# A change to a kernel

A Trainium2 kernel in raw Bass. Each change is traced through the code before it is run; then its result is given, and at the end why.

## The inputs

From the reference program:

~~~python
kernel_name = 'mk_adj_preln_d1_adj_r2_a31870'
_drawn_inputs = setup_inputs
def setup_inputs(seed: int=0):
    np.random.seed(seed)
    _w = jnp.asarray
    def _rec_inputs():
        import jax
        import jax.numpy as jnp
        _gk = jax.random.key(seed)
        x = -0.001547 + 1.001 * jax.random.normal(jax.random.fold_in(_gk, 1), (1354, 64), jnp.float32)
        _w = (1.0 + jnp.arange(1354, dtype=jnp.float32)) ** (-0.5)
        _w = _w / _w.mean()
        _pij = jnp.clip(0.0118168 * _w[:, None] * _w[None, :], 0.0, 1.0)
        _a = jax.random.uniform(jax.random.fold_in(_gk, 2), (1354, 1354)) < _pij
        _a = jnp.logical_or(_a, jnp.eye(1354, dtype=bool))
        _af = _a.astype(jnp.float32)
        _af = _af * jax.random.uniform(jax.random.fold_in(_gk, 3), (1354, 1354), jnp.float32, 0.05, 1)
        adj = _af
        return (x, adj)
    x, adj = _rec_inputs()
    def _L0_gnn_setup():
        import jax, jax.numpy as jnp
        import numpy as np
        def _laplacian(A):
            d = jnp.sum(A, axis=-1)
            dinv = 1.0 / jnp.sqrt(d)
            return A * dinv[:, None] * dinv[None, :]
        def _poly(A, theta):
            t = jax.nn.sigmoid(theta)
            N = A.shape[-1]
            P = jnp.eye(N, dtype=A.dtype)
            seg = P
            for i in range(theta.shape[0]):
                seg = seg @ A
                P = P + seg * t[i]
            return P
        key = jax.random.key(seed)
        k1, k2, k3, k4 = jax.random.split(key, 4)
        N, DIN, DOUT, K_CHEB = (2048, 64, 64, 2)
        return {'x': jax.random.normal(k1, (N, DIN), dtype=jnp.float32), 'A': jax.random.uniform(k2, (N, N), dtype=jnp.float32), 'theta': jax.random.normal(k3, (K_CHEB,), dtype=jnp.float32), 'W': jax.random.normal(k4, (DOUT, DIN), dtype=jnp.float32) / np.float32(np.sqrt(DIN)), 'b': jnp.zeros((DOUT,), dtype=jnp.float32), 'k': 4}
    _L0_gnn_all = _L0_gnn_setup()
    _L0_gnn_in = {k: v for k, v in _L0_gnn_all.items() if k in ('theta', 'W', 'b')}
    del _L0_gnn_all
    return {'x': x, 'adj': adj, 'L0_gnn_theta': _L0_gnn_in['theta'], 'L0_gnn_W': _L0_gnn_in['W'], 'L0_gnn_b': _L0_gnn_in['b']}
def setup_inputs(seed=0):
    import zlib
    import numpy as np
    out = dict(_drawn_inputs(seed))
    spreads = {'L0_gnn_b': (0.0, 0.1)}
    factors = {'L0_gnn_theta': 64.0}
    for name, (base, spread) in spreads.items():
        noise = np.random.default_rng([zlib.crc32(name.encode()), seed]).standard_normal(out[name].shape)
        drawn = base * np.exp(spread * noise) if base else spread * noise
        out[name] = jnp.asarray(drawn.astype(out[name].dtype))
    for name, factor in factors.items():
        out[name] = (out[name] * factor).astype(out[name].dtype)
    return out
~~~

## The kernel

This version passes the check below. Parts that the changes do not touch are left out, as marked.

~~~python
from contextlib import ExitStack
import concourse.bass as bass
from concourse import mybir
def poly_graph_kernel(nc, x, adj, theta, W, b, out):
    f32, f32r, bf16, u32 = mybir.dt.float32, mybir.dt.float32r, mybir.dt.bfloat16, mybir.dt.uint32
    ALU, ACT, AX = mybir.AluOpType, mybir.ActivationFunctionType, mybir.AxisListType
    P = 128
    N, F = x.shape
    FULL = N // P
    NT = FULL + 1
    LAST = N - FULL * P
    NP = NT * P
    KEEP = 4
    EPS = 1e-5
    CH = [(c, min(c + 512, N)) for c in range(0, N, 512)]
    BLK = [range(c, min(c + 4, NT)) for c in range(0, NT, 4)]
    NC = len(BLK)
    RING = 3
    XR = 3
    HEAD = 2
    def rows(k):
        return P if k < FULL else LAST
    ctx = ExitStack()
    with ctx:
        def sb(name, shape, dt=f32):
            return ctx.enter_context(nc.sbuf_tensor(name, shape, dt))
        def sem(name):
            return ctx.enter_context(nc.semaphore(name))
        A_hi = sb("A_hi", [P, NT, N], f32r)
        A_lo = sb("A_lo", [P, NT, N], f32r)
        L_hi = sb("L_hi", [P, 2, NP], f32r)
        L_lo = sb("L_lo", [P, 2, NP], f32r)
        LT = sb("LT", [P, NP])
        row_stage = sb("row_stage", [P, 2, N])
        stream = sb("stream", [P, RING, N])
        prod = sb("prod", [P, XR, N])
# ... lines 37 to 42 stand in the diff
        W_sb = sb("W_sb", [F, F])
        WT_sb = sb("WT_sb", [F, F])
        b_bc = sb("b_bc", [P, F])
        th = sb("th", [P, 2])
        t = sb("t", [P, 2])
        vec32 = sb("vec32", [P, 32])
        vec32T = sb("vec32T", [P, 32])
        deg = sb("deg", [P, NT])
        rdeg = sb("rdeg", [P, NT])
        s = sb("s", [P, NT])
        D = sb("D", [P, NT])
        yv = sb("yv", [P, NT])
        zv = sb("zv", [P, NT])
        deg2 = sb("deg2", [P, NT])
        w = sb("w", [P, NT])
        diag = sb("diag", [P, NT])
        c_col = sb("c_col", [P, NT])
        tmp = sb("tmp", [P, NT])
        mean = sb("mean", [P, NT])
        rstd = sb("rstd", [P, NT])
        top = sb("top", [P, 8])
        top2 = sb("top2", [P, 16])
# ... lines 65 to 92 stand in the diff
        deg_ready, rdeg_ready, s_ready = sem("deg_ready"), sem("rdeg_ready"), sem("s_ready")
# ... lines 94 to 100 stand in the diff
        rs_in, rs_sqrt, rs_step = sem("rs_in"), sem("rs_sqrt"), sem("rs_step")
        vec_col, vec_turned, vec_stored, vec_in = sem("vec_col"), sem("vec_turned"), sem("vec_stored"), sem("vec_in")
        mv_done = sem("mv_done")
        V_scaled, V_ready, top_ready, index_ready, weight_ready = (
            sem("V_scaled"), sem("V_ready"), sem("top_ready"), sem("index_ready"), sem("weight_ready"))
# ... lines 106 to 112 stand in the diff
        block = ctx.enter_context(nc.Block())
        @block.sync
        def _(sp):
            def load_stage(m):
                sp.dma_start(row_stage[0:rows(m), m % 2, :],
                             adj[m * P:m * P + rows(m), :]).then_inc(stage_in[m % 2], 16)
            def load_stream(n):
                k = streamed[n]
                if n >= RING:
                    old = n - RING
                    if old < MV1:
                        sp.wait_ge(lo_ready, streamed[old] + 1)
                    else:
                        sp.wait_ge(mv_done, old - MV1 + 1)
                sp.dma_start(stream[0:rows(k), n % RING, :],
                             adj[k * P:k * P + rows(k), :]).then_inc(stream_in[n % RING], 16)
            def broadcast_vector(v):
                sp.wait_ge(vec_turned, v + 1)
                for q in range(4):
                    sp.dma_start(vec_cells[q], vec32T[32 * q:32 * q + NT, :]).then_inc(vec_stored, 16)
                sp.wait_ge(vec_stored, 64 * (v + 1))
# ... lines 134 to 163 stand in the diff
            load_stage(FULL)
            sp.wait_ge(term_added, KEEP * FULL)
            sp.dma_start(out[0:FULL * P, :].rearrange("(k p) f -> p k f", p=P),
                         y_out[:, 0:FULL, :]).then_inc(out_stored, 16)
            sp.wait_ge(term_added, KEEP * NT)
            sp.dma_start(out[FULL * P:N, :], y_out[0:LAST, FULL, :]).then_inc(out_stored, 16)
            sp.wait_ge(out_stored, 32)
        @block.gpsimd
        def _(pool):
            nc.gpsimd.memset(y_out[:, FULL, :], 0.0).then_inc(x_padded, 1)
            nc.gpsimd.memset(ident[:, :], 0.0).then_inc(ident_zero, 1)
# ... lines 175 to 184 stand in the diff
                pool.sem_inc(gather_begun, 1)
                for j in range(KEEP):
                    nc.gpsimd.indirect_dma_start(
                        gathered[:, j, :], None, g_dram[:, :],
                        bass.IndirectOffsetOnAxis(ap=index[:, j:j + 1], axis=0)).then_inc(gather_in, 16)
            pool.wait_ge(index_ready, NT)
            for j in range(KEEP):
                nc.gpsimd.indirect_dma_start(
                    gathered[0:LAST, j, :], None, g_dram[:, :],
# ... lines 194 to 211 stand in the diff
                    src = row_stage[:, k, :]
                else:
                    n = k - HEAD
                    act.wait_ge(stream_in[n % RING], 16 * (n // RING + 1))
                    src = stream[0:rows(k), n % RING, :]
                if k:
# ... lines 218 to 281 stand in the diff
        def _(dve):
            v = nc.vector
            def rsqrt_newton(dst, src, step_sem, base):
                v.reciprocal(dst, dst).then_inc(step_sem, 1)
                dve.wait_ge(step_sem, base + 1)
                v.tensor_tensor(tmp[:, :], dst, dst, ALU.mult).then_inc(step_sem, 1)
                dve.wait_ge(step_sem, base + 2)
                v.tensor_tensor(tmp[:, :], tmp[:, :], src, ALU.mult).then_inc(step_sem, 1)
                dve.wait_ge(step_sem, base + 3)
                v.tensor_scalar(tmp[:, :], tmp[:, :], -0.5, 1.5, ALU.mult, ALU.add).then_inc(step_sem, 1)
                dve.wait_ge(step_sem, base + 4)
                v.tensor_tensor(dst, dst, tmp[:, :], ALU.mult).then_inc(step_sem, 1)
                dve.wait_ge(step_sem, base + 5)
# ... lines 295 to 300 stand in the diff
            dve.wait_ge(t_part, 1)
            v.reciprocal(t[:, :], t[:, :]).then_inc(t_ready, 1)
# ... lines 303 to 384 stand in the diff
                        dve.wait_ge(mv_done, NT * n + k)
                    v.tensor_tensor_reduce(out=V[0:rows(k), 0:N], in0=stream[0:rows(k), i % RING, :],
# ... lines 387 to 409 stand in the diff
            dve.wait_ge(rs_step, 14)
            v.tensor_tensor(diag[:, :], c_col[:, :], deg[:, :], ALU.mult).then_inc(rs_step, 1)
            turn_vector(2, c_col[:, :])
            dve.wait_ge(rs_step, 15)
            dve.wait_ge(vec_in, 48)
            def add_terms(r):
                dve.wait_ge(gather_in, 16 * KEEP * (r + 1))
                nr = P if not isinstance(r, int) else rows(r)
                yr = y_out[0:nr, :, :].rearrange("p k f -> p (k f)")[:, bass.ds(r * F, F)]
                for j in range(KEEP):
                    if j:
                        dve.wait_ge(term_added, KEEP * r + j)
                    v.scalar_tensor_tensor(yr, gathered[0:nr, j, :], weight[0:nr, j:j + 1], yr,
                                           ALU.mult, ALU.add).then_inc(term_added, 1)
            def rank(r, slot, previous=True):
                dve.wait_ge(U_copied, r + 1)
                v.tensor_tensor(V[:, 0:N], prod_flat[:, bass.ds(slot * N, N)], vec_bc[:, :],
                                ALU.mult).then_inc(V_scaled, 1)
                dve.wait_ge(V_scaled, r + 1)
                v.scalar_tensor_tensor(V[:, bass.ds(r * P, P)], ident[:, :], diag[:, bass.ds(r, 1)],
                                       V[:, bass.ds(r * P, P)], ALU.mult, ALU.add).then_inc(V_ready, 1)
                dve.wait_ge(V_ready, r + 1)
                if previous:
                    add_terms(r - 1)
                v.max(top[:, :], V[:, 0:N]).then_inc(top_ready, 1)
                dve.wait_ge(top_ready, r + 1)
                if previous:
                    dve.wait_ge(term_added, KEEP * r)
                v.tensor_scalar(weight[:, :], top[:, 0:KEEP], c_col[:, bass.ds(r, 1)], None,
                                ALU.mult).then_inc(weight_ready, 1)
                v.max_index(index[:, :], top[:, :], V[:, 0:N]).then_inc(index_ready, 1)
# ... lines 441 to 453 stand in the diff
                v.tensor_tensor(V[0:LAST, c0:c1], U[r % 2][0:LAST, c0:c1], vec_bc[0:LAST, c0:c1],
                                ALU.mult).then_inc(V_scaled, 1)
                if n == 0:
                    add_terms(r - 1)
                if n == 1:
                    dve.wait_ge(V_scaled, r + 2)
                    v.max(top2[0:LAST, 0:8], V[0:LAST, 0:c1]).then_inc(top_ready, 1)
            dve.wait_ge(V_scaled, r + 3)
            v.scalar_tensor_tensor(V[0:LAST, r * P:N], ident[0:LAST, 0:LAST], diag[0:LAST, r:r + 1],
                                   V[0:LAST, r * P:N], ALU.mult, ALU.add).then_inc(V_ready, 1)
            dve.wait_ge(V_ready, r + 1)
            v.max(top2[0:LAST, 8:16], V[0:LAST, CH[-1][0]:N]).then_inc(top_ready, 1)
            dve.wait_ge(top_ready, r + 2)
            v.max(top[0:LAST, :], top2[0:LAST, :]).then_inc(top_ready, 1)
            dve.wait_ge(top_ready, r + 3)
            v.max_index(index[0:LAST, :], top[0:LAST, :], V[0:LAST, 0:N]).then_inc(index_ready, 1)
            v.tensor_scalar(weight[0:LAST, :], top[0:LAST, 0:KEEP], c_col[0:LAST, r:r + 1], None,
                            ALU.mult).then_inc(weight_ready, 1)
# ... lines 472 to 474 left out
        def _(pe):
            mm = nc.tensor
            def transpose_bank(m_slot, c, bank):
                for k in BLK[c]:
                    ins = mm.transpose(T[0:rows(k), bank, (k % 4) * P:(k % 4 + 1) * P],
                                       row_stage[:, m_slot, k * P:k * P + rows(k)], ident[:, :])
                return ins
            def three_passes(p, k, c0, c1, cols):
                kr = rows(k)
                o = U[p][0:cols, c0:c1]
                hi = L_hi[0:kr, p, k * P:k * P + cols]
                lo = L_lo[0:kr, p, k * P:k * P + cols]
                mm.matmul(o, lo, A_hi[0:kr, k, c0:c1], start=(k == 0), stop=False)
                mm.matmul(o, hi, A_lo[0:kr, k, c0:c1], start=False, stop=False)
# ... lines 489 to 543 stand in the diff
                    ins = three_passes(m % 2, k, c0, c1, LAST)
                ins.then_inc(tail_chunk, 1)
_INS = ["x", "adj", "L0_gnn_theta", "L0_gnn_W", "L0_gnn_b"]
def kernel(**inputs):
    import numpy as _np
    import concourse.bacc as _bacc
    from concourse import mybir as _mybir
    from concourse.bass_utils import run_bass_kernel_spmd as _run
    nc = _bacc.Bacc("TRN2", target_bir_lowering=False, num_devices=1)
    arrays, args = {}, []
# ... lines 554 to 561 left out
~~~

## The check

Each version is built for the chip and then run in the instruction-level simulator with its race detector on. The run must end, and the outputs must be finite and agree with the reference within bounds. A version can fail by a data race, a semaphore race, a deadlock, NaN or inf, wrong values, a read of memory that it has not written, or a refusal by the build. The simulator fills memory that was never written with NaN and refuses most reads of bytes that still belong to an earlier tile.

## Change 1, to the kernel above

~~~diff
--- before.py
+++ after.py
@@ -37,6 +37,7 @@
         V = sb("V", [P, NP])
         vec_bc = sb("vec_bc", [P, N])
         y_out = sb("y_out", [P, NT, F])
+        h = sb("h", [P, NT, F])
         ident = sb("ident", [P, P])
         t0_ident = sb("t0_ident", [P, P])
         gathered = sb("gathered", [P, KEEP, F])
@@ -65,28 +66,28 @@
         weight = sb("weight", [P, KEEP])
         index = sb("index", [P, 8], u32)
         xc = V[:, 0:NT * F].rearrange("p (k f) -> p k f", f=F)
-        h = V[:, NT * F:2 * NT * F].rearrange("p (k f) -> p k f", f=F)
         prod_flat = prod[:, :, :].rearrange("p a n -> p (a n)")
-        hT = prod_flat[0:F, 0:NP]
-        g_sb = prod_flat[:, NP:NP + NT * F].rearrange("p (k f) -> p k f", f=F)
+        hT = prod[0:F, 2, :]
         act_junk = prod[:, 2, :]
         head_LT = LT[:, 0:8 * P].rearrange("p (a m q) -> p a m q", m=2, q=P)
         U = [ctx.enter_context(nc.psum_tensor(f"U{i}", [P, 3 * 512], f32)) for i in range(2)]
         T = ctx.enter_context(nc.psum_tensor("T", [P, 2, 512], f32))
-        hT_ps = U[0][0:F, 0:NP]
-        WT_ps = U[1][0:F, 1024:1024 + F]
+        hT_ps = U[1][0:F, 0:N]
+        WT_ps = U[1][0:F, 3 * 512 - F:3 * 512]
         g_ps = U[1][:, 0:NT * F].rearrange("p (k f) -> p k f", f=F)
         g_dram = nc.dram_tensor("g_scratch", [N, F], f32).ap()
         vec_dram = nc.dram_tensor("vec_scratch", [NP], f32).ap()
         vec_cells = vec_dram.rearrange("(k b q) -> b k q", b=4, q=32)
         stage_in = [sem(f"stage_in{i}") for i in range(2)]
         stream_in = [sem(f"stream_in{i}") for i in range(RING)]
-        x_in, small_in = sem("x_in"), sem("small_in")
+        x_in, theta_in, small_in = sem("x_in"), sem("theta_in"), sem("small_in")
         x_padded = sem("x_padded")
         ident_zero, ident_ready = sem("ident_zero"), sem("ident_ready")
         cleared = sem("cleared")
         th_exp, t_part, t_ready, t0i_ready = sem("th_exp"), sem("t_part"), sem("t_ready"), sem("t0i_ready")
-        ln_step, ln_sqrt_in, ln_sqrt, h_ready = sem("ln_step"), sem("ln_sqrt_in"), sem("ln_sqrt"), sem("h_ready")
+        ln_sum, ln_mean, ln_step, ln_centered = sem("ln_sum"), sem("ln_mean"), sem("ln_step"), sem("ln_centered")
+        ln_var, ln_sqrt_in, ln_sqrt, ln_newton, ln_rstd, h_ready = (
+            sem("ln_var"), sem("ln_sqrt_in"), sem("ln_sqrt"), sem("ln_newton"), sem("ln_rstd"), sem("h_ready"))
         hT_made, hT_copied, g_made, g_copied, g_stored = (
             sem("hT_made"), sem("hT_copied"), sem("g_made"), sem("g_copied"), sem("g_stored"))
         xb_ready = sem("xb_ready")
@@ -94,7 +95,6 @@
         hi_ready, lo_ready = sem("hi_ready"), sem("lo_ready")
         T_made, T_used = sem("T_made"), sem("T_used")
         hd_scaled, hd_diag, hd_Lhi, hd_Llo = sem("hd_scaled"), sem("hd_diag"), sem("hd_Lhi"), sem("hd_Llo")
-        LT_cleared = sem("LT_cleared")
         LT_scaled, LT_ready, Lhi_ready, Llo_ready = (
             sem("LT_scaled"), sem("LT_ready"), sem("Lhi_ready"), sem("Llo_ready"))
         U_done, U_copied, tail_chunk = sem("U_done"), sem("U_copied"), sem("tail_chunk")
@@ -106,7 +106,7 @@
         gather_begun, gather_in, term_added = sem("gather_begun"), sem("gather_in"), sem("term_added")
         out_stored = sem("out_stored")
         def T_count(m, c):
-            return 3 * m + c - 2
+            return 3 * m + c - 1
         streamed = list(range(HEAD, NT)) + list(range(NT)) * 2
         MV1 = NT - HEAD
         MV2 = MV1 + NT
@@ -134,30 +134,28 @@
                 sp.dma_start(vec_bc[:, :], vec_dram[0:N].partition_broadcast(P)).then_inc(vec_in, 16)
             load_stage(0)
             load_stage(1)
-            for n in range(MV1):
+            for n in range(MV1 + 1):
                 load_stream(n)
-            for n in range(MV1, MV1 + RING):
-                load_stream(n)
-            broadcast_vector(0)
             sp.wait_ge(lo_ready, HEAD)
-            sp.wait_ge(T_made, NC)
+            sp.wait_ge(T_made, NC + 1)
             load_stage(2)
             load_stage(3)
-            for n in range(MV1 + RING, MV2 + RING):
+            broadcast_vector(0)
+            for n in range(MV1 + 1, MV2 + RING):
                 load_stream(n)
-                if n == MV2:
+                if n == MV1 + 5:
                     sp.wait_ge(T_made, T_count(2, NC - 1))
                     load_stage(4)
+                if n == MV1 + 8:
+                    sp.wait_ge(T_made, T_count(3, NC - 1))
+                    load_stage(5)
             broadcast_vector(1)
             for n in range(MV2 + RING, len(streamed)):
                 load_stream(n)
-                if n == MV2 + RING + 2:
-                    sp.wait_ge(T_made, T_count(3, NC - 1))
-                    load_stage(5)
             broadcast_vector(2)
             with sp.Fori(3, FULL // 2) as pair:
                 for i in range(2):
-                    sp.wait_ge(T_made, 6 * pair + 3 * (i - 2))
+                    sp.wait_ge(T_made, 6 * pair + (3 * i - 5))
                     sp.dma_start(row_stage[:, i, :],
                                  adj[bass.ds((2 * pair + i) * P, P), :]).then_inc(stage_in[i], 16)
             sp.wait_ge(T_made, T_count(FULL - 2, NC - 1))
@@ -175,10 +173,24 @@
             pool.wait_ge(ident_zero, 1)
             nc.gpsimd.affine_select(out=ident[:, :], in_=ident[:, :], compare_op=ALU.not_equal, fill=1.0,
                                     base=0, pattern=[[-1, P]], channel_multiplier=1).then_inc(ident_ready, 1)
+            pool.wait_ge(x_in, 32)
+            mean_bc = mean[:, :].unsqueeze(2).to_broadcast([P, NT, F])
+            rstd_bc = rstd[:, :].unsqueeze(2).to_broadcast([P, NT, F])
+            pool.wait_ge(ln_mean, 1)
+            nc.gpsimd.tensor_tensor(xc, y_out[:, :, :], mean_bc, ALU.subtract).then_inc(ln_step, 1)
+            pool.wait_ge(ln_step, 1)
+            nc.gpsimd.tensor_tensor(h[:, :, :], xc, xc, ALU.mult).then_inc(ln_centered, 1)
+            nc.gpsimd.tensor_scalar(xc, xc, 0.0, None, ALU.max).then_inc(ln_step, 1)
+            pool.wait_ge(small_in, 32)
+            nc.gpsimd.tensor_tensor(y_out[:, :, :], y_out[:, :, :],
+                                    b_bc[:, :].unsqueeze(1).to_broadcast([P, NT, F]), ALU.add).then_inc(xb_ready, 1)
+            pool.wait_ge(ln_step, 2)
+            pool.wait_ge(ln_rstd, 1)
+            nc.gpsimd.tensor_tensor(h[:, :, :], xc, rstd_bc, ALU.mult).then_inc(h_ready, 1)
             pool.wait_ge(g_copied, 1)
             pool.dma_start(g_dram[0:FULL * P, :].rearrange("(k p) f -> p k f", p=P),
-                           g_sb[:, 0:FULL, :]).then_inc(g_stored, 16)
-            pool.dma_start(g_dram[FULL * P:N, :], g_sb[0:LAST, FULL, :]).then_inc(g_stored, 16)
+                           h[:, 0:FULL, :]).then_inc(g_stored, 16)
+            pool.dma_start(g_dram[FULL * P:N, :], h[0:LAST, FULL, :]).then_inc(g_stored, 16)
             pool.wait_ge(g_stored, 32)
             with pool.Fori(0, FULL) as r:
                 pool.wait_ge(index_ready, r + 1)
@@ -194,18 +206,9 @@
                     bass.IndirectOffsetOnAxis(ap=index[0:LAST, j:j + 1], axis=0)).then_inc(gather_in, 16)
         @block.scalar
         def _(act):
-            act.wait_ge(x_padded, 1)
-            act.dma_start(y_out[:, 0:FULL, :], x[0:FULL * P, :].rearrange("(k p) f -> p k f", p=P)).then_inc(x_in, 16)
-            act.dma_start(y_out[0:LAST, FULL, :], x[FULL * P:N, :]).then_inc(x_in, 16)
-            act.dma_start(th[:, :], theta.partition_broadcast(P)).then_inc(small_in, 16)
-            act.dma_start(b_bc[:, :], b.partition_broadcast(P)).then_inc(small_in, 16)
-            act.dma_start(W_sb[:, :], W).then_inc(small_in, 16)
-            act.wait_ge(small_in, 48)
+            act.dma_start(th[:, :], theta.partition_broadcast(P)).then_inc(theta_in, 16)
+            act.wait_ge(theta_in, 16)
             nc.scalar.activation(t[:, :], th[:, :], ACT.Exp, scale=-1.0).then_inc(th_exp, 1)
-            act.wait_ge(ln_sqrt_in, 1)
-            nc.scalar.activation(rstd[:, :], mean[:, :], ACT.Sqrt).then_inc(ln_sqrt, 1)
-            act.wait_ge(hT_made, 1)
-            nc.scalar.activation(hT, hT_ps, ACT.Copy).then_inc(hT_copied, 1)
             def row_sum(k):
                 if k < HEAD:
                     act.wait_ge(stage_in[k], 16)
@@ -218,64 +221,103 @@
                     act.wait_ge(deg_ready, k)
                 nc.scalar.activation(act_junk[0:rows(k), :], src, ACT.Copy,
                                      accum_out=deg[0:rows(k), k:k + 1]).then_inc(deg_ready, 1)
+            def head_scale(k, m0, m1, count):
+                kr = rows(k)
+                nc.scalar.activation(head_LT[0:kr, k % 4, m0:m1, :], T[0:kr, m0:m1, (k % 4) * P:(k % 4 + 1) * P],
+                                     ACT.Copy, scale=s[0:kr, k:k + 1]).then_inc(hd_scaled, 1)
+                act.wait_ge(hd_scaled, count)
+            def head_high(k, m0, m1):
+                kr = rows(k)
+                nc.scalar.activation(L_hi[0:kr, m0:m1, k * P:(k + 1) * P], head_LT[0:kr, k % 4, m0:m1, :],
+                                     ACT.Copy).then_inc(hd_Lhi, 1)
             act.wait_ge(cleared, 1)
             row_sum(0)
+            act.wait_ge(T_made, 1)
+            act.wait_ge(s_ready, 1)
+            head_scale(0, 0, 1, 1)
+            act.wait_ge(hd_diag, 1)
+            head_high(0, 0, 1)
+            act.wait_ge(T_made, 2)
+            head_scale(0, 1, 2, 2)
+            head_high(0, 1, 2)
             row_sum(1)
-            for k in range(NT):
-                kr = rows(k)
+            act.wait_ge(x_padded, 1)
+            act.dma_start(y_out[:, 0:FULL, :], x[0:FULL * P, :].rearrange("(k p) f -> p k f", p=P)).then_inc(x_in, 16)
+            act.dma_start(y_out[0:LAST, FULL, :], x[FULL * P:N, :]).then_inc(x_in, 16)
+            act.dma_start(b_bc[:, :], b.partition_broadcast(P)).then_inc(small_in, 16)
+            act.dma_start(W_sb[:, :], W).then_inc(small_in, 16)
+            for k in range(1, NT):
                 if k % 4 == 0:
-                    act.wait_ge(T_made, k // 4 + 1)
+                    act.wait_ge(T_made, k // 4 + 2)
+                if k + 1 < NT:
+                    row_sum(k + 1)
                 act.wait_ge(s_ready, k + 1)
                 if k >= 4:
-                    act.wait_ge(hd_Llo, k - 3)
-                scaled = nc.scalar.activation(head_LT[0:kr, k % 4, :, :],
-                                              T[0:kr, :, (k % 4) * P:(k % 4 + 1) * P], ACT.Copy,
-                                              scale=s[0:kr, k:k + 1])
-                scaled.then_inc(hd_scaled, 1)
-                if k + 2 < NT:
-                    row_sum(k + 2)
-                act.wait_ge(hd_scaled, k + 1)
+                    act.wait_ge(hd_Llo, k - 2)
+                head_scale(k, 0, 2, k + 2)
                 if k < HEAD:
                     act.wait_ge(hd_diag, k + 1)
                 if k % 4 == 3 or k == NT - 1:
                     act.sem_inc(T_used, 1)
-                nc.scalar.activation(L_hi[0:kr, :, k * P:(k + 1) * P], head_LT[0:kr, k % 4, :, :],
-                                     ACT.Copy).then_inc(hd_Lhi, 1)
-            act.wait_ge(rs_in, 1)
-            nc.scalar.activation(D[:, :], deg[:, :], ACT.Sqrt).then_inc(rs_sqrt, 1)
-            def transpose_scaled(m, p, bank0):
+                head_high(k, 0, 2)
+                if k == 6:
+                    act.wait_ge(ln_sqrt_in, 1)
+                    nc.scalar.activation(rstd[:, :], mean[:, :], ACT.Sqrt).then_inc(ln_sqrt, 1)
+                if k == NT - 2:
+                    act.wait_ge(rs_in, 1)
+                    nc.scalar.activation(D[:, :], deg[:, :], ACT.Sqrt).then_inc(rs_sqrt, 1)
+            def scale_bank(c, bank):
+                for k in BLK[c]:
+                    ins = nc.scalar.activation(LT[0:rows(k), k * P:(k + 1) * P],
+                                               T[0:rows(k), bank, (k % 4) * P:(k % 4 + 1) * P],
+                                               ACT.Copy, scale=s[0:rows(k), k:k + 1])
+                return ins
+            def scale_tile(m, bank0):
+                act.wait_ge(Llo_ready, m - 3 + NC)
                 for c in range(NC):
-                    act.wait_ge(T_made, 3 * m + (c - 2))
-                    for k in BLK[c]:
-                        ins = nc.scalar.activation(LT[0:rows(k), k * P:(k + 1) * P],
-                                                   T[0:rows(k), (bank0 + c) % 2, (k % 4) * P:(k % 4 + 1) * P],
-                                                   ACT.Copy, scale=s[0:rows(k), k:k + 1])
-                    ins.then_inc(T_used, 1)
+                    act.wait_ge(T_made, 3 * m + (c - 1))
+                    scale_bank(c, (bank0 + c) % 2).then_inc(T_used, 1)
+            def high_tile(m, p):
                 act.wait_ge(LT_ready, m - 1)
+                act.wait_ge(U_done, m - 1)
                 nc.scalar.activation(L_hi[:, p, :], LT[:, :], ACT.Copy).then_inc(Lhi_ready, 1)
             def copy_product(m, p, slot):
                 act.wait_ge(U_done, m + 1)
-                nc.scalar.activation(prod[:, slot, :] if isinstance(slot, int) else
-                                     prod_flat[:, bass.ds(slot * N, N)],
+                nc.scalar.activation(prod_flat[:, bass.ds(slot * N, N)],
                                      U[p][:, 0:N], ACT.Copy).then_inc(U_copied, 1)
-            act.wait_ge(LT_cleared, 1)
-            act.wait_ge(U_done, 1)
-            transpose_scaled(2, 0, 0)
-            act.wait_ge(g_stored, 32)
-            copy_product(0, 0, 0)
-            for m in (2, 3):
-                copy_product(m - 1, (m - 1) % 2, m - 1)
-                act.wait_ge(Llo_ready, m - 1)
-                transpose_scaled(m + 1, (m + 1) % 2, (m + 1) % 2)
+            for c in range(NC):
+                act.wait_ge(hd_Llo, (10, 12, 12)[c])
+                act.wait_ge(T_made, T_count(2, c))
+                scale_bank(c, c % 2).then_inc(T_used, 1)
+                act.wait_ge(T_used, NC + c + 1)
+                if c == 0:
+                    act.wait_ge(LT_ready, 1)
+                if c == NC - 1:
+                    act.wait_ge(U_done, 1)
+                cols = slice(BLK[c][0] * P, (BLK[c][-1] + 1) * P)
+                nc.scalar.activation(L_hi[:, 0, cols], LT[:, cols], ACT.Copy).then_inc(Lhi_ready, 1)
+                if c == 0:
+                    copy_product(0, 0, 0)
+            copy_product(1, 1, 1)
+            scale_tile(3, 1)
+            act.wait_ge(hT_made, 1)
+            nc.scalar.activation(hT, hT_ps, ACT.Copy).then_inc(hT_copied, 1)
+            nc.scalar.activation(WT_sb[:, :], WT_ps, ACT.Copy).then_inc(hT_copied, 1)
+            high_tile(3, 1)
+            act.wait_ge(g_made, 1)
+            nc.scalar.activation(h[:, :, :], g_ps, ACT.Copy).then_inc(g_copied, 1)
+            scale_tile(4, 0)
+            high_tile(4, 0)
+            copy_product(2, 0, 2)
             act.wait_ge(rs_in, 2)
             nc.scalar.activation(w[:, :], deg2[:, :], ACT.Sqrt).then_inc(rs_sqrt, 1)
             with act.Fori(2, FULL // 2) as pair:
                 for i in range(2):
                     m = 2 * pair
+                    scale_tile(m + (i + 1), (i + 1) % 2)
+                    high_tile(m + (i + 1), (i + 1) % 2)
                     act.wait_ge(V_scaled, m + (i - 3))
                     copy_product(m + (i - 1), (i + 1) % 2, (m + (i - 1)) % XR)
-                    act.wait_ge(Llo_ready, m + (i - 1))
-                    transpose_scaled(m + (i + 1), (i + 1) % 2, (i + 1) % 2)
             act.wait_ge(V_scaled, FULL - 3)
             copy_product(FULL - 1, 1, (FULL - 1) % XR)
         @block.vector
@@ -295,6 +337,7 @@
             v.memset(vec32[:, :], 0.0)
             v.memset(yv[:, :], 0.0)
             v.memset(zv[:, :], 0.0)
+            v.memset(LT[:, FULL * P:NP], 0.0)
             v.memset(deg[:, :], 1.0).then_inc(cleared, 1)
             dve.wait_ge(th_exp, 1)
             v.tensor_scalar_add(t[:, :], t[:, :], 1.0).then_inc(t_part, 1)
@@ -303,82 +346,94 @@
             dve.wait_ge(t_ready, 1)
             dve.wait_ge(ident_ready, 1)
             v.tensor_scalar(t0_ident[:, :], ident[:, :], t[:, 0:1], None, ALU.mult).then_inc(t0i_ready, 1)
-            dve.wait_ge(x_in, 32)
-            v.reduce_sum(mean[:, :], y_out[:, :, :], AX.X).then_inc(ln_step, 1)
-            dve.wait_ge(ln_step, 1)
-            v.tensor_scalar(mean[:, :], mean[:, :], 1.0 / F, None, ALU.mult).then_inc(ln_step, 1)
-            dve.wait_ge(ln_step, 2)
-            v.tensor_tensor(xc, y_out[:, :, :], mean[:, :].unsqueeze(2).to_broadcast([P, NT, F]),
-                            ALU.subtract).then_inc(ln_step, 1)
-            dve.wait_ge(ln_step, 3)
-            v.tensor_tensor(h, xc, xc, ALU.mult).then_inc(ln_step, 1)
-            dve.wait_ge(ln_step, 4)
-            v.reduce_sum(mean[:, :], h, AX.X).then_inc(ln_step, 1)
-            dve.wait_ge(ln_step, 5)
-            v.tensor_scalar(mean[:, :], mean[:, :], 1.0 / F, EPS, ALU.mult, ALU.add).then_inc(ln_sqrt_in, 1)
-            dve.wait_ge(ln_sqrt_in, 1)
-            dve.wait_ge(ln_sqrt, 1)
-            rsqrt_newton(rstd[:, :], mean[:, :], ln_step, 5)
-            v.scalar_tensor_tensor(h, xc, 0.0, rstd[:, :].unsqueeze(2).to_broadcast([P, NT, F]),
-                                   ALU.max, ALU.mult).then_inc(h_ready, 1)
-            dve.wait_ge(small_in, 48)
-            v.tensor_tensor(y_out[:, :, :], y_out[:, :, :], b_bc[:, :].unsqueeze(1).to_broadcast([P, NT, F]),
-                            ALU.add).then_inc(xb_ready, 1)
-            dve.wait_ge(hT_made, 1)
-            v.tensor_copy(WT_sb[:, :], WT_ps).then_inc(hT_copied, 1)
-            for k in range(NT):
-                kr = rows(k)
+            def source(k):
+                return row_stage[:, k, :] if k < HEAD else stream[0:rows(k), (k - HEAD) % RING, :]
+            def high(k):
                 if k < HEAD:
                     dve.wait_ge(stage_in[k], 16)
-                    src = row_stage[:, k, :]
                 else:
-                    n = k - HEAD
-                    dve.wait_ge(stream_in[n % RING], 16 * (n // RING + 1))
-                    src = stream[0:kr, n % RING, :]
-                v.tensor_copy(A_hi[0:kr, k, :], src).then_inc(hi_ready, 1)
+                    dve.wait_ge(stream_in[(k - HEAD) % RING], 16 * ((k - HEAD) // RING + 1))
+                v.tensor_copy(A_hi[0:rows(k), k, :], source(k)).then_inc(hi_ready, 1)
+            def low(k):
+                dve.wait_ge(hi_ready, k + 1)
+                v.tensor_tensor(A_lo[0:rows(k), k, :], source(k), A_hi[0:rows(k), k, :].bitcast(f32),
+                                ALU.subtract).then_inc(lo_ready, 1)
+            def scale_of(k):
                 dve.wait_ge(deg_ready, k + 1)
                 v.reciprocal(rdeg[:, k:k + 1], deg[:, k:k + 1]).then_inc(rdeg_ready, 1)
                 dve.wait_ge(rdeg_ready, k + 1)
                 v.tensor_scalar(s[:, k:k + 1], rdeg[:, k:k + 1], t[:, 1:2], None, ALU.mult).then_inc(s_ready, 1)
-                dve.wait_ge(hi_ready, k + 1)
-                v.tensor_tensor(A_lo[0:kr, k, :], src, A_hi[0:kr, k, :].bitcast(f32),
-                                ALU.subtract).then_inc(lo_ready, 1)
-                if k == 1:
-                    dve.wait_ge(g_made, 1)
-                    v.tensor_copy(g_sb[:, :, :], g_ps).then_inc(g_copied, 1)
-                if k < HEAD:
-                    dve.wait_ge(hd_scaled, k + 1)
-                    dve.wait_ge(t0i_ready, 1)
-                    v.tensor_tensor(head_LT[:, k, k, :], head_LT[:, k, k, :], t0_ident[:, :],
-                                    ALU.add).then_inc(hd_diag, 1)
-                dve.wait_ge(hd_Lhi, k + 1)
-                v.tensor_tensor(L_lo[0:kr, :, k * P:(k + 1) * P], head_LT[0:kr, k % 4, :, :],
-                                L_hi[0:kr, :, k * P:(k + 1) * P].bitcast(f32), ALU.subtract).then_inc(hd_Llo, 1)
-            dve.wait_ge(hd_Llo, NT)
-            v.memset(LT[:, FULL * P:NP], 0.0).then_inc(LT_cleared, 1)
-            v.tensor_scalar(deg[:, :], deg[:, :], 1.0, None, ALU.mult).then_inc(rs_in, 1)
-            dve.wait_ge(rs_sqrt, 1)
-            rsqrt_newton(D[:, :], deg[:, :], rs_step, 0)
+            def head_diagonal(k, count):
+                dve.wait_ge(hd_scaled, count)
+                v.tensor_tensor(head_LT[:, k, k, :], head_LT[:, k, k, :], t0_ident[:, :], ALU.add).then_inc(hd_diag, 1)
+            def head_low(k, m0, m1, count):
+                dve.wait_ge(hd_Lhi, count)
+                kr = rows(k)
+                v.tensor_tensor(L_lo[0:kr, m0:m1, k * P:(k + 1) * P], head_LT[0:kr, k % 4, m0:m1, :],
+                                L_hi[0:kr, m0:m1, k * P:(k + 1) * P].bitcast(f32), ALU.subtract).then_inc(hd_Llo, 1)
             def turn_vector(n, col):
                 v.tensor_copy(vec32[:, 0:NT], col).then_inc(vec_col, 1)
                 dve.wait_ge(vec_col, n + 1)
                 if n >= 1:
                     dve.wait_ge(vec_stored, 64 * n)
                 v.transpose(vec32T[:, :], vec32[:, :]).then_inc(vec_turned, 1)
-            def split_L(m, p):
+            dve.wait_ge(t0i_ready, 1)
+            high(0)
+            scale_of(0)
+            low(0)
+            head_diagonal(0, 1)
+            head_low(0, 0, 1, 1)
+            high(1)
+            head_low(0, 1, 2, 2)
+            scale_of(1)
+            low(1)
+            head_diagonal(1, 3)
+            for k in range(1, NT):
+                if k + 1 < NT:
+                    high(k + 1)
+                    scale_of(k + 1)
+                head_low(k, 0, 2, k + 2)
+                if k + 1 < NT:
+                    low(k + 1)
+                if k == 4:
+                    dve.wait_ge(x_in, 32)
+                    v.reduce_sum(mean[:, :], y_out[:, :, :], AX.X).then_inc(ln_sum, 1)
+                    dve.wait_ge(ln_sum, 1)
+                    v.tensor_scalar(mean[:, :], mean[:, :], 1.0 / F, None, ALU.mult).then_inc(ln_mean, 1)
+                if k == 6:
+                    dve.wait_ge(ln_centered, 1)
+                    v.reduce_sum(mean[:, :], h[:, :, :], AX.X).then_inc(ln_var, 1)
+                    dve.wait_ge(ln_var, 1)
+                    v.tensor_scalar(mean[:, :], mean[:, :], 1.0 / F, EPS, ALU.mult, ALU.add).then_inc(ln_sqrt_in, 1)
+                if k == 7:
+                    dve.wait_ge(ln_sqrt_in, 1)
+                    dve.wait_ge(ln_sqrt, 1)
+                    rsqrt_newton(rstd[:, :], mean[:, :], ln_newton, 0)
+                    dve.sem_inc(ln_rstd, 1)
+                if k == NT - 2:
+                    v.tensor_scalar(deg[:, :], deg[:, :], 1.0, None, ALU.mult).then_inc(rs_in, 1)
+                    dve.wait_ge(rs_sqrt, 1)
+                    rsqrt_newton(D[:, :], deg[:, :], rs_step, 0)
+                    turn_vector(0, D[:, :])
+            def add_diagonal(m):
                 dve.wait_ge(T_used, 3 * m)
                 v.tensor_tensor(LT[:, bass.ds(m * P, P)], LT[:, bass.ds(m * P, P)], t0_ident[:, :],
                                 ALU.add).then_inc(LT_ready, 1)
-                dve.wait_ge(Lhi_ready, m - 1)
-                v.tensor_tensor(L_lo[:, p, :] if isinstance(p, int) else L_lo_flat[:, bass.ds(p * NP, NP)],
-                                LT[:, :],
-                                L_hi[:, p, :].bitcast(f32) if isinstance(p, int) else
+            def low_L(m, p):
+                dve.wait_ge(Lhi_ready, m - 2 + NC)
+                v.tensor_tensor(L_lo_flat[:, bass.ds(p * NP, NP)], LT[:, :],
                                 L_hi_flat[:, bass.ds(p * NP, NP)].bitcast(f32),
+                                ALU.subtract).then_inc(Llo_ready, 1)
+            def low_L2(c):
+                cols = slice(BLK[c][0] * P, (BLK[c][-1] + 1) * P)
+                dve.wait_ge(Lhi_ready, c + 1)
+                v.tensor_tensor(L_lo[:, 0, cols], LT[:, cols], L_hi[:, 0, cols].bitcast(f32),
                                 ALU.subtract).then_inc(Llo_ready, 1)
             L_lo_flat = L_lo[:, :, :].rearrange("p a n -> p (a n)")
             L_hi_flat = L_hi[:, :, :].rearrange("p a n -> p (a n)")
-            def times_vector(n, dst):
-                for k in range(NT):
+            def times_vector(n, dst, k0, k1):
+                dve.wait_ge(vec_in, 16 * (n + 1))
+                for k in range(k0, k1):
                     i = (MV1, MV2)[n] + k
                     dve.wait_ge(stream_in[i % RING], 16 * (i // RING + 1))
                     if NT * n + k:
@@ -387,23 +442,33 @@
                                            in1=vec_bc[0:rows(k), :], scale=1.0, scalar=0.0,
                                            op0=ALU.mult, op1=ALU.add,
                                            accum_out=dst[0:rows(k), k:k + 1]).then_inc(mv_done, 1)
-                dve.wait_ge(mv_done, NT * (n + 1))
-            turn_vector(0, D[:, :])
-            split_L(2, 0)
-            dve.wait_ge(vec_in, 16)
-            times_vector(0, yv)
+            dve.wait_ge(T_used, NC + 1)
+            v.tensor_tensor(LT[:, 2 * P:3 * P], LT[:, 2 * P:3 * P], t0_ident[:, :], ALU.add).then_inc(LT_ready, 1)
+            low_L2(0)
+            low_L2(1)
+            dve.wait_ge(h_ready, 1)
+            times_vector(0, yv, 0, 1)
+            low_L2(2)
+            times_vector(0, yv, 1, 5)
+            add_diagonal(3)
+            times_vector(0, yv, 5, 8)
+            low_L(3, 1)
+            times_vector(0, yv, 8, NT)
+            dve.wait_ge(mv_done, NT)
             v.tensor_tensor(tmp[:, :], s[:, :], yv[:, :], ALU.mult).then_inc(rs_step, 1)
             dve.wait_ge(rs_step, 6)
             turn_vector(1, tmp[:, :])
-            split_L(3, 1)
-            dve.wait_ge(vec_in, 32)
-            times_vector(1, zv)
+            times_vector(1, zv, 0, 5)
+            add_diagonal(4)
+            times_vector(1, zv, 5, 6)
+            low_L(4, 0)
+            times_vector(1, zv, 6, NT)
+            dve.wait_ge(mv_done, 2 * NT)
             v.scalar_tensor_tensor(deg2[:, :], yv[:, :], t[:, 0:1], zv[:, :], ALU.mult, ALU.add).then_inc(rs_step, 1)
             dve.wait_ge(rs_step, 7)
             v.tensor_tensor(deg2[:, :], deg2[:, :], D[:, :], ALU.mult).then_inc(rs_step, 1)
             dve.wait_ge(rs_step, 8)
             v.tensor_scalar_add(deg2[:, :], deg2[:, :], 1.0).then_inc(rs_in, 1)
-            split_L(4, 0)
             dve.wait_ge(rs_sqrt, 2)
             rsqrt_newton(w[:, :], deg2[:, :], rs_step, 8)
             v.tensor_tensor(c_col[:, :], D[:, :], w[:, :], ALU.mult).then_inc(rs_step, 1)
@@ -441,13 +506,16 @@
                 dve.wait_ge(weight_ready, r + 1)
                 dve.wait_ge(index_ready, r + 1)
             rank(0, 0, previous=False)
-            with dve.Fori(0, 3) as i:
+            with dve.Fori(0, 2) as i:
+                add_diagonal(i + 5)
                 rank(2 * i + 1, (2 * i + 1) % XR)
-                split_L(i + 5, (i + 1) % 2)
+                low_L(i + 5, (i + 1) % 2)
                 rank(2 * i + 2, (2 * i + 2) % XR)
-            with dve.Fori(7, FULL) as r:
-                split_L(r + 1, (r + 1) % 2)
+            with dve.Fori(5, FULL - 1) as r:
+                add_diagonal(r + 2)
+                low_L(r + 2, r % 2)
                 rank(r, r % XR)
+            rank(FULL - 1, (FULL - 1) % XR)
             r = FULL
             for n, (c0, c1) in enumerate(CH):
                 dve.wait_ge(tail_chunk, n + 1)
@@ -489,55 +557,72 @@
                 return mm.matmul(o, hi, A_hi[0:kr, k, c0:c1], start=False, stop=(k == NT - 1))
             pe.wait_ge(ident_ready, 1)
             pe.wait_ge(stage_in[0], 16)
-            transpose_bank(0, 0, 0)
-            pe.wait_ge(small_in, 48)
-            mm.transpose(WT_ps, W_sb[:, :], ident[0:F, 0:F])
-            pe.wait_ge(h_ready, 1)
-            for k in range(NT):
-                ins = mm.transpose(hT_ps[:, k * P:(k + 1) * P], h[:, k, :], ident[:, :])
-            ins.then_inc(hT_made, 1)
+            transpose_bank(0, 0, 0).then_inc(T_made, 1)
             pe.wait_ge(stage_in[1], 16)
             transpose_bank(1, 0, 1).then_inc(T_made, 1)
-            pe.wait_ge(hT_copied, 2)
-            for k in range(NT):
-                ins = mm.matmul(g_ps[:, k, :], hT[:, k * P:(k + 1) * P], WT_sb[:, :], start=True, stop=True)
-            ins.then_inc(g_made, 1)
             for k in range(NT):
                 if k in (3, 7):
                     pe.wait_ge(T_used, k // 4 + 1)
                     transpose_bank(0, k // 4 + 1, 0)
                     transpose_bank(1, k // 4 + 1, 1).then_inc(T_made, 1)
+                if k == NT - 1:
+                    pe.wait_ge(stage_in[0], 32)
+                    pe.wait_ge(T_used, NC)
+                    transpose_bank(0, 0, 0).then_inc(T_made, 1)
+                    transpose_bank(0, 1, 1).then_inc(T_made, 1)
                 pe.wait_ge(lo_ready, k + 1)
-                pe.wait_ge(hd_Llo, k + 1)
-                if k == 0:
-                    pe.wait_ge(g_copied, 1)
                 for m in range(HEAD):
+                    if k == 0:
+                        pe.wait_ge(hd_Llo, m + 1)
+                    elif m == 0:
+                        pe.wait_ge(hd_Llo, k + 2)
                     for c0, c1 in CH:
                         ins = three_passes(m, k, c0, c1, P)
                     if k == NT - 1:
                         ins.then_inc(U_done, 1)
-            pe.wait_ge(stage_in[0], 32)
-            for c in range(NC):
-                pe.wait_ge(T_used, NC + max(c - 1, 0))
-                transpose_bank(0, c, c % 2).then_inc(T_made, 1)
-            def multiply(m, p):
-                pe.wait_ge(Llo_ready, m - 1)
+            pe.wait_ge(T_used, NC + 1)
+            transpose_bank(0, 2, 0).then_inc(T_made, 1)
+            def transpose_h():
+                pe.wait_ge(U_copied, 2)
+                pe.wait_ge(h_ready, 1)
+                for k in range(NT):
+                    mm.transpose(hT_ps[:, k * P:k * P + rows(k)], h[0:rows(k), k, :], ident[0:rows(k), 0:rows(k)])
+                pe.wait_ge(small_in, 32)
+                mm.transpose(WT_ps, W_sb[:, :], ident[0:F, 0:F]).then_inc(hT_made, 1)
+            def multiply_h():
+                pe.wait_ge(hT_copied, 2)
+                for k in range(NT):
+                    ins = mm.matmul(g_ps[0:rows(k), k, :], hT[:, k * P:k * P + rows(k)], WT_sb[:, :],
+                                    start=True, stop=True)
+                ins.then_inc(g_made, 1)
+            def multiply(m, p, first=False):
+                if not first:
+                    pe.wait_ge(Llo_ready, m - 2 + NC)
                 pe.wait_ge(U_copied, m - 1)
                 for n, (c0, c1) in enumerate(CH):
                     for k in range(NT):
+                        if first and n == 0 and k % 4 == 0:
+                            pe.wait_ge(Llo_ready, k // 4 + 1)
                         ins = three_passes(p, k, c0, c1, P)
+                        for c in {(0, 0): (0, 1), (0, 6): (2,)}.get((n, k), ()):
+                            if c == 0:
+                                pe.wait_ge(stage_in[1 - p], 8 * m + (16 if p == 0 else 24))
+                            pe.wait_ge(T_used, 3 * m + (c - 1))
+                            transpose_bank(1 - p, c, (1 - p + c) % 2).then_inc(T_made, 1)
+                    if first and n == 0:
+                        transpose_h()
+                    if first and n == 1:
+                        multiply_h()
                     if n == len(CH) - 1:
                         ins.then_inc(U_done, 1)
-                    for c in ((0, 1), (2,), ())[n]:
-                        if c == 0:
-                            pe.wait_ge(stage_in[1 - p], 8 * m + (16 if p == 0 else 24))
-                        pe.wait_ge(T_used, 3 * m + (c - 1))
-                        transpose_bank(1 - p, c, (1 - p + c) % 2).then_inc(T_made, 1)
-            with pe.Fori(1, FULL // 2) as pair:
+            multiply(2, 0, first=True)
+            pe.wait_ge(g_copied, 1)
+            multiply(3, 1)
+            with pe.Fori(2, FULL // 2) as pair:
                 multiply(2 * pair, 0)
                 multiply(2 * pair + 1, 1)
             m = FULL
-            pe.wait_ge(Llo_ready, m - 1)
+            pe.wait_ge(Llo_ready, m - 2 + NC)
             pe.wait_ge(U_copied, m - 1)
             for c0, c1 in CH:
                 for k in range(NT):
~~~

### Trace

1. Hunks in order.
- Buffers: `h` gets its own SBUF tensor; `hT` moves to `prod` slot 2, `hT_ps` to `U[1]`; `g_sb` goes and g lands in `h`.
- Semaphores: `theta_in`, `ln_*` added, `LT_cleared` gone; `T_count` is now 3m+c-1.
- Sync: load order, `T_made` constants.
- Pool: most of the layer norm and the bias add.
- Scalar: split head scaling, `L_hi` of tile 2 in three pieces, h/g copies.
- Vector: pipelined head, `add_diagonal` split from `low_L`, new rank loops.
- Tensor: earlier transposes, h and g work inside `multiply(2)`.

2. Space. N=1354, NT=11, LAST=74, NP=1408. Bytes per partition:
- A pair 119152, L pair 22528, LT 5632, row_stage 10832, stream and prod 32496: 190640.
- V 5632, vec_bc 5416, y_out and h 5632: 207320.
- ident pair 1024, gathered 1024, W/WT/b 768, th/t 16, vec32 pair 256, thirteen 44-byte columns 572, top/top2/weight/index 144: 211124.

The Trainium skill's SBUF page gives about 208 KiB. That leaves about 1,700, more than 32-byte rounding of some forty tensors needs (under 600). PSUM stays 3+3+2 banks.

3. `T_made` count. Increments are 1 (m0 block 0), 2 (m1 block 0), 3 at k=3, 4 at k=7, 5 and 6 at k=10, then 7. `T_count(2,c)` = 5,6,7; tile 3 is 8,9,10. Sync's `T_made, NC + 1` = 4 means both head rows are fully transposed. In the loop, pair=3 waits 13 and 16 = `T_count(4,2)` and `T_count(5,2)`. All agree.

4. Head counts. `hd_scaled`, `hd_Lhi` and `hd_Llo` are 1,2 for k=0, then k+2. Scalar's `hd_Llo, k - 2` before reusing slot k%4 is exactly `head_low(k-4)`: k=4 waits 2, k=10 waits 8. `hd_diag` 1 precedes `head_high(0,0,1)`; `head_diagonal(1,3)` waits for `head_scale(1,0,2,3)`. PE waits 1 and 2 at k=0, k+2 later.

5. Does the head deadlock? Scalar at k=4 wants `T_made` 3; PE reaches k=3 after `hd_Llo` 4 and needs `T_used` 1, given at scalar k=3. Vector at k=4 waits `deg_ready` 6 from `row_sum(5)`, run after that `T_made`. At k=8 `T_made` 4 needs `hd_Llo` 8 and `T_used` 2, both earlier. At k=6 scalar waits `ln_sqrt_in`, which vector gives after `low(7)`, whose row sum scalar already issued; pool's `ln_centered` needs only `ln_mean` from k=4. At k=9 `rs_in` follows `head_low(9)` (Lhi 11), already issued by scalar. No cycle.

6. Suspicion: tile 2, c=0 writes LT columns 0..511, head slots 0 and 1, yet waits `hd_Llo` 10, while slot 1's last reader, `head_low(9)`, is count 11. The next line waits `T_made` 5; PE makes that at k=10, after k=9 passed `pe.wait_ge(hd_Llo, k + 2)` = 11. Ordered through PE. c=1 covers slot 2 (k=10) with 12.

7. `L_hi[:, 0, cols]` is rewritten in pieces while the head product of m=0 may run. Columns 0..1023 are k=0..7, read before the k=10 transposes; the TensorE page says matmuls complete in program order, so `T_made` 5 and 6 cover them. The last piece waits `U_done` 1. `low_L2(c)` follows `Lhi_ready` c+1.

8. The LT tail memset has lost its own semaphore; it stands before `memset(deg).then_inc(cleared)` on the FIFO vector queue, and scalar waits `cleared`. Columns 1280..1407 are outside `head_LT`. Later scaling writes only rows 0..73, so the other rows are initialized.

9. T banks from tile 2 on. Tile 2 c=2 into bank 0 waits `T_used` 4. Tile 3 uses banks 1,0,1 after `T_used` 5,6,7; tile 4 uses 0,1,0 after 8,9,10. The 7 comes from `scale_tile(3)` c=0, needing `Llo_ready` 3; `low_L2(2)` depends on `h_ready` and the first vector product, neither on PE's later work. Stages: 32 for load 3, 48 for loads 4 and 5, 96 for load 10. Sync's n=14 and n=17 waits are `T_made` 7 and 10; both come without those loads.

10. h and g. `transpose_h` writes U1 after `U_copied` 2 and `h_ready`. `hT_ps` ends at 1354, `WT_ps` begins at 1472. `prod` slot 2 as `act_junk` ended before `s_ready` 11. `multiply_h` waits `hT_copied` 2, both copies on scalar, so g cannot overwrite `hT_ps` early. The g copy also reads partitions 74..127 of the last block: product 1 wrote U1 there, so it is finite, and only `h[0:LAST, FULL]` is stored. `multiply(3)` waits `g_copied`; `copy_product(2,0,2)` comes after `g_made`, so hT is no longer read.

11. Pool. The centered write waits `ln_mean` and `x_in`; the square waits `ln_step` 1. Then `tensor_scalar(xc, xc, ...)` writes what the square reads, with no wait. Is that a race? The GPSIMD page says a core starts the next instruction after its share of the previous, and both touch the same partitions, so on the chip the read precedes the write. `mean` is rewritten only after `ln_centered`, and h only after `ln_rstd`, which follows the variance sum. Operands are all SBUF fp32.

12. `xb_ready` has no visible waiter, while vector later updates `y_out`. The bias add precedes the `h_ready` instruction on the same pool cores; vector waits `h_ready` and then `gather_in`, itself issued by pool after `g_copied`. V, which holds `xc`, is overwritten by `times_vector` only after `h_ready`.

13. Streams: n=9 waits `lo_ready` 9, n=11 waits 11, n=12 waits `mv_done` 1, n=22 waits 11. `scale_of` precedes `low`, so scalar's row sum is covered too. `broadcast_vector(0)` needs only `low(10)`, n=8. `broadcast_vector(1)` overwrites `vec_bc` after `mv_done` 11.

14. Rank loops: rank 0; 1..4 with tiles 5,6; 5..8 with tiles 7..10; then 9. `add_diagonal(5)` waits `T_used` 15; scalar needs `Llo_ready` 5 and `multiply(4)`, which needs `U_copied` 3: available. `high_tile(5)` waits `LT_ready` 4, `U_done` 4. Product 3 waits `V_scaled` 1. Middle trip r=5: `low_L(7,1)` waits `Lhi_ready` 8, behind `U_done` 6. Last: rank 8 wants `U_copied` 9, scalar needs `V_scaled` 6; the tail wants `Llo_ready` 11, the count after tile 10.

15. Weighing. No missing wait or cycle was found. The riskiest new access is the LT slot reuse in step 6, closed by `T_made` 5 behind `hd_Llo` 11; next is pool's in-place clamp, which rests on per-core order alone. The forecast is a pass, with residual doubt over how strictly pool's program order is credited.

Verdict before the run: it passes the check (chance of passing: 84 in 100).

### Result

The version passed the check.

## Why change 1 passed

A near version failed with a data race:

~~~text
RaceCondition: Single-core race (core 0)
READ(L_hi) without proper synchronization with prior op WRITE(L_hi) which is Activation instruction #73, but this READ is only synchronized with Activation instructions through #70.
Prior Instruction I-400 : ACT Activation wait:S[U_done]>=2 out=[dt.float32r@L_hi_set+1408:[[2816, 128], [1, 1408]]] in=[dt.float32@LT_set:[[1408, 128], [1, 1408]], 0, 1, 0] func=ActivationFunctionType.Copy  update:S[Lhi_ready]++1
[cut]
~~~

From that version to this one:

~~~diff
--- before.py
+++ after.py
@@ -421,5 +421,5 @@
                                 ALU.add).then_inc(LT_ready, 1)
             def low_L(m, p):
-                dve.wait_ge(Lhi_ready, m - 3 + NC)
+                dve.wait_ge(Lhi_ready, m - 2 + NC)
                 v.tensor_tensor(L_lo_flat[:, bass.ds(p * NP, NP)], LT[:, :],
                                 L_hi_flat[:, bass.ds(p * NP, NP)].bitcast(f32),
@@ -507,13 +507,14 @@
                 dve.wait_ge(index_ready, r + 1)
             rank(0, 0, previous=False)
-            with dve.Fori(0, 3) as i:
+            with dve.Fori(0, 2) as i:
                 add_diagonal(i + 5)
                 rank(2 * i + 1, (2 * i + 1) % XR)
                 low_L(i + 5, (i + 1) % 2)
                 rank(2 * i + 2, (2 * i + 2) % XR)
-            with dve.Fori(7, FULL) as r:
-                add_diagonal(r + 1)
-                low_L(r + 1, (r + 1) % 2)
+            with dve.Fori(5, FULL - 1) as r:
+                add_diagonal(r + 2)
+                low_L(r + 2, r % 2)
                 rank(r, r % XR)
+            rank(FULL - 1, (FULL - 1) % XR)
             r = FULL
             for n, (c0, c1) in enumerate(CH):
@@ -597,5 +598,5 @@
             def multiply(m, p, first=False):
                 if not first:
-                    pe.wait_ge(Llo_ready, m - 3 + NC)
+                    pe.wait_ge(Llo_ready, m - 2 + NC)
                 pe.wait_ge(U_copied, m - 1)
                 for n, (c0, c1) in enumerate(CH):
@@ -622,5 +623,5 @@
                 multiply(2 * pair + 1, 1)
             m = FULL
-            pe.wait_ge(Llo_ready, m - 3 + NC)
+            pe.wait_ge(Llo_ready, m - 2 + NC)
             pe.wait_ge(U_copied, m - 1)
             for c0, c1 in CH:
~~~

The easiest place to break is the count behind `Lhi_ready`. Tile 2's `L_hi` is now written in three pieces, each with one increment, so those counts are 1 to 3. Tile 3's `high_tile` makes 4, and tile m makes m + 1. `low_L` waits `m - 2 + NC`, which with NC = 3 is exactly m + 1.

The near version waited `m - 3 + NC`: for tile 3 that is 3, already met by tile 2's last piece. Its message names the unprotected write: `wait:S[U_done]>=2`, output at `L_hi_set+1408`, one `Lhi_ready` increment. That is `high_tile(3, 1)` into slot 1.

The cut message does not name the reader; it is likely `low_L(3, 1)`. `add_diagonal(3)` had waited `T_used` 9, raised by the last scaling of tile 3. The hT and WT copies and then `high_tile(3, 1)` come after it, which fits #70 against #73. PE's `multiply(3, 1)` is the less likely reader, since `pe.wait_ge(g_copied, 1)` is raised after that write on the scalar queue.

The same shift applies to `Llo_ready`, where the tensor waits also became `m - 2 + NC`. The rule comes from the code's increments; the message confirms its breach.

The trace in hindsight. The forecast was right. Step 7 matched tile 2's three pieces to `low_L2`, and step 14 checked the later counts: `Lhi_ready` 8 for tile 7 and `Llo_ready` 11 after tile 10. Both recount.

The trace did not write out tile 3, the first whole tile after the split, whose `low_L(3, 1)` needs 4; that is where the near version failed. Its closing step named the LT reuse and pool's in-place clamp as riskiest instead.

The pass settles the doubt about how the checker treats the clamp; on the chip the argument rests on both Pool instructions using the same partitions. Step 12's "no visible waiter" stays limited to the printed lines.

To carry over. When one tile's write is split into several increments of a semaphore, recount every later wait on it, starting with the first unsplit tile. A wait one short can be met by the previous tile's last piece.
